# A change to a kernel

A Trainium2 kernel in raw Bass. Each change is traced through the code before it is run; then its result is given, and at the end why.

## The inputs

From the reference program:

~~~python
kernel_name = 'mk_macaron_d1_jaxref_r4_5ff95c'
~~~

The reference program's inputs, by name, type and shape:

~~~text
L0_attn_x: float32 [4, 2048, 256]
L0_attn_W_q: float32 [256, 256]
L0_attn_W_k: float32 [256, 256]
L0_attn_W_v: float32 [256, 256]
L0_attn_W_g: float32 [256, 256]
L0_attn_W_o: float32 [256, 256]
L0_attn_log_decay: float32 [256]
L0_ffn_norm_g: float32 [256]
L0_ffn_norm_b: float32 [256]
L0_ffn_slot_g: float32 [256]
L0_ffn_slot_b: float32 [256]
L0_ffn_scale: float32 [1]
L0_ffn_slot_embeds: float32 [16, 64, 256]
L0_ffn_Wg: float32 [16, 256, 512]
L0_ffn_bg: float32 [16, 512]
L0_ffn_Wu: float32 [16, 256, 512]
L0_ffn_bu: float32 [16, 512]
L0_ffn_Wd: float32 [16, 512, 256]
L0_ffn_bd: float32 [16, 256]
~~~

## The kernel

This version passes the check below. Parts that the changes do not touch are left out, as marked.

~~~python
from contextlib import ExitStack
import concourse.bass as bass
from concourse import mybir
F32 = mybir.dt.float32
F32R = mybir.dt.float32r
ALU = mybir.AluOpType
ACT = mybir.ActivationFunctionType
AX_X = mybir.AxisListType.X
P = 128
B, T, D = 4, 2048, 256
E, S, F = 16, 64, 512
CHUNK = 32
EPS = 1e-5
KD = D // P
KF = F // P
SL = E * S
NSC = SL // P
GT = 4
GN = GT * P
NG = T // GN
BANK = 512
HB = SL // BANK
DMA = 16
class Scope:
# ... lines 25 to 27 left out
    def sb(self, name, shape, dt=F32):
        return self.ctx.enter_context(self.nc.sbuf_tensor(self.tag + name, shape, dt))
    def ps(self, name, shape):
        return self.ctx.enter_context(self.nc.psum_tensor(self.tag + name, shape, F32))
    def sem(self, name):
        self.sems.append(self.nc.alloc_semaphore(self.tag + name))
        return self.sems[-1]
# ... lines 35 to 43 left out
def pool_wait(pool, c, sem, value, col=0):
    pool.wait_ge(sem, value)
    pool.tensor_tensor(c["pool_carrier"][:, col:col + 1], c["minus_half"][:, 0:1], c["minus_half"][:, 0:1], ALU.add)
def setup_stage(nc, c, prm):
    with ExitStack() as ctx:
        al = Scope(nc, ctx, "su_")
# ... lines 50 to 52 left out
        stats, mv = al.sb("stats", [P, NSC, 6]), al.sb("mv", [P, NSC, 2])
        var_eps, rstd = al.sb("var_eps", [P, NSC]), al.sb("rstd", [P, NSC])
        norm_g, norm_b, shifted = al.sb("norm_g", [P, D]), al.sb("norm_b", [P, D]), al.sb("shifted", [P, NSC, D])
        tr = [al.ps(f"tr{i}", [P, BANK]) for i in range(2)]
        loads, const_done, ident_zero = al.sem("loads"), al.sem("const_done"), al.sem("ident_zero")
        stats_done, mv_done, var_done = al.sem("stats_done"), al.sem("mv_done"), al.sem("var_done")
        rstd_done, emb_step, emb_done = al.sem("rstd_done"), al.sem("emb_step"), al.sem("emb_done")
        tr_done, hi_done, lo_done = al.sem("tr_done"), al.sem("hi_done"), al.sem("lo_done")
        bias_tr, bias_done = al.sem("bias_tr"), al.sem("bias_done")
# ... lines 62 to 82 left out
        def _(pool):
            pool.memset(c["ones"][:, :], 1.0).then_inc(const_done, 1)
            pool.memset(c["minus_half"][:, :], -0.5).then_inc(const_done, 1)
            pool.memset(c["ident"][:, :], 0.0).then_inc(ident_zero, 1)
            pool.wait_ge(ident_zero, 1)
            pool.affine_select(out=c["ident"][:, :], in_=c["ident"][:, :], compare_op=ALU.not_equal, fill=1.0,
                               base=0, pattern=[[-1, P]], channel_multiplier=1).then_inc(const_done, 1)
            pool.wait_ge(mv_done, NSC)
            pool.tensor_scalar(var_eps[:, :], mv[:, :, 1], 1.0, EPS, ALU.mult, ALU.add).then_inc(var_done, 1)
            pool.wait_ge(var_done, 1)
            pool.wait_ge(const_done, 3)
            pool.tensor_tensor(rstd[:, :], var_eps[:, :], c["minus_half"][:, 0:NSC], ALU.pow).then_inc(rstd_done, 1)
        @block.vector
        def _(dve):
# ... lines 97 to 99 left out
            for t in range(NSC):
                dve.wait_ge(stats_done, t + 1)
                dve.bn_aggr(mv[:, t, :], stats[:, t, :]).then_inc(mv_done, 1)
            dve.wait_ge(rstd_done, 1)
            dve.wait_ge(mv_done, NSC)
            for t in range(NSC):
                dve.tensor_scalar(emb[:, t, :], emb[:, t, :], mv[:, t, 0:1], rstd[:, t:t + 1],
                                  ALU.subtract, ALU.mult).then_inc(emb_step, 1)
            dve.wait_ge(emb_step, NSC)
            dve.tensor_tensor(emb[:, :, :], emb[:, :, :], slot_g[:, :].unsqueeze(1).to_broadcast([P, NSC, D]),
                              ALU.mult).then_inc(emb_step, 1)
# ... lines 111 to 114 left out
            dve.tensor_scalar(emb[:, :, :], emb[:, :, :], scale[:, 0:1], None, ALU.mult).then_inc(emb_step, 1)
            dve.wait_ge(emb_step, NSC + 3)
            dve.tensor_tensor(shifted[:, :, :], emb[:, :, :], norm_b[:, :].unsqueeze(1).to_broadcast([P, NSC, D]),
                              ALU.mult).then_inc(emb_step, 1)
            dve.tensor_tensor(emb[:, :, :], emb[:, :, :], norm_g[:, :].unsqueeze(1).to_broadcast([P, NSC, D]),
                              ALU.mult).then_inc(emb_done, 1)
            dve.wait_ge(emb_step, NSC + 4)
            dve.tensor_reduce(c["slot_shift"][:, :], shifted[:, :, :], AX_X, ALU.add).then_inc(emb_step, 1)
            for n in range(KD * HB):
                k, h = n // HB, n % HB
                dve.wait_ge(hi_done, n + 1)
                dve.tensor_tensor(c["emb_lo"][:, k, h * BANK:(h + 1) * BANK], tr[n % 2][:, :],
                                  rd(c["emb_hi"][:, k, h * BANK:(h + 1) * BANK]), ALU.subtract).then_inc(lo_done, 1)
        @block.tensor
        def _(pe):
            pe.wait_ge(const_done, 3)
            pe.wait_ge(emb_done, 1)
            for n in range(KD * HB):
# ... lines 133 to 135 left out
                for j in range(BANK // P):
                    mm = pe.transpose(tr[n % 2][:, j * P:(j + 1) * P], emb[:, h * (BANK // P) + j, k * P:(k + 1) * P],
                                      c["ident"][:, :])
                mm.then_inc(tr_done, 1)
            pe.wait_ge(lo_done, KD * HB)
            for i in range(2):
                mm = pe.transpose(tr[0][:, i * E * KF:(i + 1) * E * KF], bias_rows[:, i, :],
                                  c["ident"][0:E * KF, 0:E * KF])
            mm.then_inc(bias_tr, 1)
        @block.scalar
        def _(act):
            for n in range(KD * HB):
                k, h = n // HB, n % HB
                act.wait_ge(tr_done, n + 1)
                act.activation(c["emb_hi"][:, k, h * BANK:(h + 1) * BANK], tr[n % 2][:, :], ACT.Copy).then_inc(hi_done, 1)
            act.wait_ge(bias_tr, 1)
            act.activation(c["biases"][:, :], tr[0][:, 0:2 * E * KF], ACT.Copy).then_inc(bias_done, 1)
def route_stage(nc, c, tag, x_in, slots, neg_row_max, logits_dram, xn_dram):
    with ExitStack() as ctx:
        al = Scope(nc, ctx, tag)
        lt = al.sb("lt", [P, NG, NSC, GN])
        et = al.sb("et", [P, NSC, GN])
        xin = [al.sb(f"xin{i}", [P, GT, D]) for i in range(2)]
        over_chunks = al.sb("over_chunks", [P, GN])
        xT_hi = [al.sb(f"xT_hi{i}", [P, KD, GN], F32R) for i in range(2)]
        xT_lo = [al.sb(f"xT_lo{i}", [P, KD, GN], F32R) for i in range(2)]
        xback = [al.sb(f"xback{i}", [P, GT, D]) for i in range(2)]
        xs_hi = [al.sb(f"xs_hi{i}", [P, D], F32R) for i in range(2)]
        xs_lo = [al.sb(f"xs_lo{i}", [P, D], F32R) for i in range(2)]
        e_hi = [al.sb(f"e_hi{i}", [P, SL], F32R) for i in range(2)]
# ... lines 166 to 172 stand in the diff
        ps_t = [al.ps(f"ps_t{i}", [P, BANK]) for i in range(HB)]
        ps_s = [al.ps(f"ps_s{i}", [P, BANK]) for i in range(KD * HB)]
        x_loaded = [al.sem(f"x_loaded{i}") for i in range(2)]
        xn_stored = [al.sem(f"xn_stored{i}") for i in range(2)]
        xback_loaded = [al.sem(f"xback_loaded{i}") for i in range(2)]
        lt_stored = [al.sem(f"lt_stored{g}") for g in range(NG)]
        stats_done, mv_done, var_done, rstd_done = (al.sem(n) for n in ("stats_done", "mv_done", "var_done", "rstd_done"))
        xn_done, chunk_max, row_tr, row_max_done = (al.sem(n) for n in ("xn_done", "chunk_max", "row_tr", "row_max_done"))
        scaled, slots_done = al.sem("scaled"), al.sem("slots_done")
        xT_tr, xT_hi_done, xT_lo_done = (al.sem(n) for n in ("xT_tr", "xT_hi_done", "xT_lo_done"))
        logit_mm, logit_out, max_done = (al.sem(n) for n in ("logit_mm", "logit_out", "max_done"))
        exp_done, e_tr, e_hi_done, e_lo_done = (al.sem(n) for n in ("exp_done", "e_tr", "e_hi_done", "e_lo_done"))
        xs_hi_done, xs_done, dispatched = (al.sem(n) for n in ("xs_hi_done", "xs_done", "dispatched"))
        tsum_done, inv_done, diag_done = (al.sem(n) for n in ("tsum_done", "inv_done", "diag_done"))
        inv_mm, inv_out = al.sem("inv_mm"), al.sem("inv_out")
# ... lines 188 to 195 left out
        def exp_of(g, fill):
            return et if fill else lt[:, g, :, :]
# ... lines 198 to 200 left out
        def _(sp):
            x_g = x_in.rearrange("b (g p t) d -> (b g) p t d", g=NG, t=GT)
            def load_x(i, par):
                sp.dma_start(xin[par][:, :, :], x_g[i]).then_inc(x_loaded[par], DMA)
            def store_xn(i, par):
                sp.wait_ge(xn_done, i + 1)
                sp.dma_start(xn_dram[i], xin[par][:, :, :]).then_inc(xn_stored[par], DMA)
# ... lines 208 to 218 left out
            def emit(b, fill, drain):
                for g in range(NG):
                    i = b * NG + g
                    par = (g + 1) % 2
                    if drain and (fill or g < NG - 1):
                        load_back(i, par)
                    if fill and not drain and g == NG - 1:
                        sp.wait_ge(xn_stored[0], DMA)
                        sp.dma_start(xback[0][:, :, :], xn_dram[0]).then_inc(xback_loaded[0], DMA)
                    if fill and exists(b, g, 3):
# ... lines 229 to 231 left out
                    if fill and exists(b, g, 2):
                        store_xn(i + 2, g % 2)
                    if fill:
                        sp.wait_ge(logit_out, NSC * (i + 1))
                        sp.dma_start(logits_dram[i], lt[:, g, :, :]).then_inc(lt_stored[g], DMA)
            batches(sp, emit)
            for s in lt_stored:
                sp.wait_ge(s, B * DMA)
            for s in xn_stored:
# ... lines 241 to 263 stand in the diff
        def _(dve):
            for s in (xs_done, tsum_done, scaled, e_lo_done):
                dve.sem_inc(s, 1)
            def token_stats(i, par):
                dve.wait_ge(x_loaded[par], DMA * (i // 2 + 1))
                for t in range(GT):
                    dve.bn_stats(stats[par][:, t, :], xin[par][:, t, :]).then_inc(stats_done, 1)
                dve_wait(dve, c, stats_done, GT * (i + 1))
                for t in range(GT):
                    dve.bn_aggr(mv[par][:, t, :], stats[par][:, t, :]).then_inc(mv_done, 1)
            def transposed_lo(i, par, k):
                dve.wait_ge(xT_hi_done, KD * i + k + 1)
                dve.tensor_tensor(xT_lo[par][:, k, :], ps_t[k][:, :], rd(xT_hi[par][:, k, :]),
                                  ALU.subtract).then_inc(xT_lo_done, 1)
            def logits_out(b, g, i, sc, drain):
                dve.wait_ge(logit_mm, NSC * i + sc + 1)
                if drain:
                    dve.wait_ge(exp_done, NSC * (i - NG) + sc + 1)
# ... lines 282 to 292 left out
            def row_max(g, b, i):
                dve.wait_ge(row_tr, 2 + i)
                dve.tensor_reduce(neg_row_max[:, b, g, :], ps_t[0][:, :].rearrange("p (t s) -> p t s", s=P), AX_X,
                                  ALU.max, negate=True).then_inc(row_max_done, 1)
            def token_parts(j, par, t):
                dve.wait_ge(xs_hi_done, GT * j + t + 1)
                dve.tensor_tensor(xs_lo[t % 2][:, :], xback[par][:, t, :], rd(xs_hi[t % 2][:, :]),
                                  ALU.subtract).then_inc(xs_done, 1)
            def exp_lo(j, t, h):
                n = HB * (GT * j + t) + h
# ... lines 303 to 310 stand in the diff
                for g in range(NG):
                    i = b * NG + g
                    j = i - NG
                    def out(sc):
                        if fill:
                            logits_out(b, g, i, sc, drain)
                            if sc >= 2:
                                over_chunks_max(g, i, sc - 1)
                    nxt = fill and exists(b, g, 1)
                    nxt2 = fill and exists(b, g, 2)
                    def tile(t):
                        if drain:
# ... lines 323 to 337 left out
                    if drain and g == NG - 1:
                        dve.wait_ge(exp_done, NSC * (j + 1))
# ... lines 340 to 344 left out
                        dve.tensor_tensor(diag[:, :, :], c["ident"][:, :].unsqueeze(1).to_broadcast([P, NSC, P]),
                                          inv[:, :].unsqueeze(2).to_broadcast([P, NSC, P]),
                                          ALU.mult).then_inc(diag_done, 1)
# ... lines 348 to 352 left out
                    if fill:
                        over_chunks_max(g, i, NSC - 1)
                        if g == NG - 1:
                            dve.wait_ge(logit_out, NSC * (i + 1))
                            if drain:
                                dve.wait_ge(exp_done, NSC * (j + 1))
# ... lines 359 to 361 left out
                    if drain:
                        if g == NG - 1:
                            dve.wait_ge(dispatched, 1 + GT * (j + 1))
                            dve.wait_ge(inv_out, 1 + HB * b)
                            for k in range(KD):
                                for h in range(HB):
                                    dve.tensor_tensor(
# ... lines 369 to 371 left out
                                        ALU.mult).then_inc(scaled, 1)
            batches(dve, emit)
        @block.scalar
        def _(act):
            def transposed_hi(i, par, k):
                act.wait_ge(xT_tr, KD * i + k + 1)
                act.activation(xT_hi[par][:, k, :], ps_t[k][:, :], ACT.Copy).then_inc(xT_hi_done, 1)
            def exponentials(g, fill, chunks):
                for sc in chunks:
                    act.activation(exp_of(g, fill)[:, sc, :], lt[:, g, sc, :], ACT.Exp, bias=neg_max[:, sc:sc + 1],
                                   accum_out=gsum[:, sc, g:g + 1]).then_inc(exp_done, 1)
# ... lines 383 to 385 left out
            def emit(b, fill, drain):
                for g in range(NG):
                    i = b * NG + g
                    j = i - NG
                    if drain and fill and g > 0:
                        act.wait_ge(e_tr, 1 + HB * GT * j)
                        exponentials(g, True, range(NSC))
                    if fill and exists(b, g, 1):
                        for k in range(KD):
                            transposed_hi(i + 1, (g + 1) % 2, k)
                    if drain:
                        for t in range(GT):
# ... lines 398 to 400 left out
                            act.activation(xs_hi[t % 2][:, :], xback[g % 2][:, t, :], ACT.Copy).then_inc(xs_hi_done, 1)
                            for h in range(HB):
                                act.wait_ge(e_tr, 1 + HB * (GT * j + t) + h + 1)
                                act.activation(e_hi[t % 2][:, h * BANK:(h + 1) * BANK], ps_t[h][:, :],
                                               ACT.Copy).then_inc(e_hi_done, 1)
# ... lines 406 to 412 stand in the diff
                                act.wait_ge(inv_mm, 1 + HB * (b - 1) + h + 1)
                                act.activation(inv_rows[:, h * BANK:(h + 1) * BANK], ps_t[h][:, :],
                                               ACT.Copy).then_inc(inv_out, 1)
                    if fill and g == NG - 1:
                        act.wait_ge(max_done, b + 1)
# ... lines 418 to 422 left out
                        exponentials(0, more, range(NSC))
                    if drain and g == NG - 1:
# ... lines 425 to 432 left out
        def _(pe):
            def transpose_tokens(i, par):
                pe.wait_ge(xn_done, i + 1)
                for k in range(KD):
                    for t in range(GT):
                        mm = pe.transpose(ps_t[k][:, t * P:(t + 1) * P], xin[par][:, t, k * P:(k + 1) * P],
                                          c["ident"][:, :])
                    mm.then_inc(xT_tr, 1)
            def logits(i, par, sc, start_of_phase):
                if sc == 0:
                    pe.wait_ge(xT_lo_done, KD * (i + 1))
                if not (start_of_phase and sc < 2):
                    pe.wait_ge(logit_out, NSC * i + sc - 1)
                cols = slice(sc * P, (sc + 1) * P)
                for k in range(KD):
                    pe.matmul(ps_l[sc % 2][:, :], c["emb_hi"][:, k, cols], xT_hi[par][:, k, :], start=k == 0, stop=False)
                    pe.matmul(ps_l[sc % 2][:, :], c["emb_hi"][:, k, cols], xT_lo[par][:, k, :], start=False, stop=False)
                    mm = pe.matmul(ps_l[sc % 2][:, :], c["emb_lo"][:, k, cols], xT_hi[par][:, k, :],
                                   start=False, stop=k == KD - 1)
                mm.then_inc(logit_mm, 1)
            def transpose_row_max(i):
                pe.wait_ge(chunk_max, (NSC - 1) * (i + 1))
                for t in range(GT):
                    mm = pe.transpose(ps_t[0][:, t * P:(t + 1) * P], over_chunks[:, t * P:(t + 1) * P], c["ident"][:, :])
                mm.then_inc(row_tr, 1)
            def transpose_exp(j, g, t, fill):
                for h in range(HB):
                    for n in range(BANK // P):
                        mm = pe.transpose(ps_t[h][:, n * P:(n + 1) * P],
                                          exp_of(g, fill)[:, h * (BANK // P) + n, t * P:(t + 1) * P], c["ident"][:, :])
                    mm.then_inc(e_tr, 1)
            def dispatch(b, g, j, t):
# ... lines 465 to 470 left out
                for k in range(KD):
                    cols = slice(k * P, (k + 1) * P)
                    for h in range(HB):
                        half = slice(h * BANK, (h + 1) * BANK)
                        pe.matmul(ps_s[k * HB + h][:, :], xs_hi[t % 2][:, cols], e_hi[t % 2][:, half], start=start, stop=False)
                        pe.matmul(ps_s[k * HB + h][:, :], xs_hi[t % 2][:, cols], e_lo[t % 2][:, half], start=False, stop=False)
                    for h in range(HB):
                        half = slice(h * BANK, (h + 1) * BANK)
                        mm = pe.matmul(ps_s[k * HB + h][:, :], xs_lo[t % 2][:, cols], e_hi[t % 2][:, half],
                                       start=False, stop=stop)
                mm.then_inc(dispatched, 1)
# ... lines 482 to 484 left out
            def emit(b, fill, drain):
                for g in range(NG):
# ... lines 487 to 489 left out
                    mm = (lambda sc: logits(i, g % 2, sc, begin)) if fill else (lambda sc: None)
                    nxt = fill and exists(b, g, 1)
                    mm(0)
                    if nxt:
                        pe.wait_ge(xT_lo_done, KD * (i + 1))
                        if not begin:
                            pe.wait_ge(row_max_done, i)
                        if drain:
                            pe.wait_ge(e_lo_done, 1 + HB * GT * j)
                            if g == 0:
                                pe.wait_ge(inv_out, 1 + HB * (b - 1))
# ... lines 501 to 507 stand in the diff
                        else:
                            pe.wait_ge(row_max_done, min(i, LAST + 1))
                            pe.wait_ge(e_lo_done, 1 + HB * GT * j)
                            if g == 0:
                                pe.wait_ge(inv_out, 1 + HB * (b - 1))
                        transpose_exp(j, g, 0, fill)
                    mm(3)
                    mm(4)
                    for t in range(GT):
                        if drain:
                            pe.wait_ge(e_lo_done, 1 + HB * (GT * j + t + 1))
                            if t < GT - 1:
                                transpose_exp(j, g, t + 1, fill)
                            elif g == NG - 1:
                                pe.wait_ge(diag_done, b)
                                for h in range(HB):
# ... lines 524 to 529 stand in the diff
                    if fill:
                        if nxt:
                            pe.wait_ge(xT_lo_done, KD * (i + 2))
                        if drain and g == NG - 1:
                            pe.wait_ge(inv_out, 1 + HB * b)
                        transpose_row_max(i)
            batches(pe, emit)
def expert_stage(nc, c, tag, prm, slots, eout):
    with ExitStack() as ctx:
        al = Scope(nc, ctx, tag)
# ... lines 540 to 554 left out
        gate_up_loaded = [al.sem(f"gate_up_loaded{q}") for q in range(2)]
        down_loaded = [al.sem(f"down_loaded{q}") for q in range(2)]
        bd_loaded = [al.sem(f"bd_loaded{q}") for q in range(2)]
        names = ("gate_up_hi", "gate_lo", "up_lo", "down_hi", "down_lo", "in_hi_done", "in_lo_done", "hidden_mm",
                 "gelu_done", "hidden_out", "h_hi_done", "h_lo_done", "down_mm", "eout_done")
        (gate_up_hi, gate_lo, up_lo, down_hi, down_lo, in_hi_done, in_lo_done, hidden_mm,
         gelu_done, hidden_out, h_hi_done, h_lo_done, down_mm, eout_done) = (al.sem(n) for n in names)
# ... lines 562 to 594 left out
        def _(pool):
            def emit(pair, first):
                for q in range(2):
                    e = 2 * pair + q
                    pool.wait_ge(gate_up_hi, 2 * (e + 1))
                    pool.tensor_tensor(lo["u"][q][:, :, :], raw["u"][q][:, :, :], rd(hi["u"][q][:, :, :]),
                                       ALU.subtract).then_inc(up_lo, 1)
# ... lines 602 to 604 left out
                    pool.tensor_scalar(hi["d"][q][:, :, :], raw["d"][q][:, :, :], 1.0, 0.0, ALU.mult, ALU.add).then_inc(down_hi, 1)
                    pool.wait_ge(down_hi, e + 1)
                    pool.tensor_tensor(lo["d"][q][:, :, :], raw["d"][q][:, :, :], rd(hi["d"][q][:, :, :]),
                                       ALU.subtract).then_inc(down_lo, 1)
            pairs(pool, emit)
        @block.scalar
        def _(act):
            def weights_hi(e, pair, q, first):
# ... lines 613 to 615 left out
                for n in "gu":
                    act.activation(hi[n][q][:, :, :], raw[n][q][:, :, :], ACT.Copy).then_inc(gate_up_hi, 1)
                act.activation(in_hi[q][:, :, :].rearrange("p k (b s) -> p k b s", s=S), slots[:, :, e, :, :],
                               ACT.Copy).then_inc(in_hi_done, 1)
            weights_hi(0, 0, 0, True)
            def emit(pair, first, last):
                for q in range(2):
                    e = 2 * pair + q
                    if not (last and q == 1):
# ... lines 625 to 634 left out
                    act.activation(h_hi[q][:, :, :], gel[q][:, :, :], ACT.Copy).then_inc(h_hi_done, 1)
# ... lines 636 to 640 left out
        def _(dve):
            def parts_lo(e, q):
                dve.wait_ge(gate_up_hi, 2 * e + 1)
                dve.tensor_tensor(lo["g"][q][:, :, :], raw["g"][q][:, :, :], rd(hi["g"][q][:, :, :]),
                                  ALU.subtract).then_inc(gate_lo, 1)
                dve.wait_ge(in_hi_done, e + 1)
                for k in range(KD):
                    last = dve.tensor_tensor(in_lo[q][:, k, :].rearrange("p (b s) -> p b s", s=S), slots[:, k, e, :, :],
# ... lines 649 to 679 left out
        def _(pe):
            def hidden(e, q, first):
# ... lines 682 to 684 left out
                for f in range(KF):
                    if not (first and q == 0):
                        pe.wait_ge(hidden_out, KF * (e - 1) + f + 1)
                    cols = slice(f * P, (f + 1) * P)
                    for i, n in enumerate("gu"):
                        out = ps_h[f][:, i * R:(i + 1) * R]
                        for k in range(KD):
                            pe.matmul(out, hi[n][q][:, k, cols], in_hi[q][:, k, :], start=k == 0, stop=False)
                            pe.matmul(out, hi[n][q][:, k, cols], in_lo[q][:, k, :], start=False, stop=False)
                            mm = pe.matmul(out, lo[n][q][:, k, cols], in_hi[q][:, k, :], start=False, stop=k == KD - 1)
                    mm.then_inc(hidden_mm, 1)
            def down(e, q, first):
# ... lines 697 to 700 left out
                for r in range(R // P):
                    out, rows = ps_o[q][:, r * D:(r + 1) * D], slice(r * P, (r + 1) * P)
                    for f in range(KF):
                        pe.matmul(out, h_hi[q][:, f, rows], hi["d"][q][:, f, :], start=f == 0, stop=False)
                        pe.matmul(out, h_hi[q][:, f, rows], lo["d"][q][:, f, :], start=False, stop=False)
                        mm = pe.matmul(out, h_lo[q][:, f, rows], hi["d"][q][:, f, :], start=False, stop=f == KF - 1)
# ... lines 707 to 716 left out
def combine_stage(nc, c, tag, x_in, x_out, logits_dram, neg_row_max, eout):
    NT = T // P
    W = 2 * D + 2
    LO = D + 2
    BY_POOL = (3, 6)
    BY_DVE = tuple(sc for sc in range(NSC) if sc not in BY_POOL)
    with ExitStack() as ctx:
        al = Scope(nc, ctx, tag)
# ... lines 725 to 727 left out
        xin = [al.sb(f"xin{i}", [P, GT, D]) for i in range(2)]
# ... lines 729 to 814 left out
        def _(dve):
# ... lines 816 to 824 left out
            def finish(n, par, t, first):
# ... lines 826 to 832 left out
                dve.scalar_tensor_tensor(out=xout[par][:, t, :], in0=ps_y[t][:, 0:D], scalar=half_inv[t][:, :],
                                         in1=xin[par][:, t, :], op0=ALU.mult, op1=ALU.add).then_inc(finished, 1)
            def prepare(n, par, done):
                order = ("s0", "s1", "s2", "l0", "s3", "l1", "s4", "l2", "f0", "s5", "s6", "l4", "f1", "s7", "l5", "f2", "l7")
                for what, at in order:
                    if what == "s":
                        shift(n, par, int(at))
                    elif what == "l":
# ... lines 841 to 843 left out
            for sc in range(NSC):
                dve.wait_ge(eo_hi_done, sc + 1)
                dve.tensor_tensor(eo[:, 0, sc, LO:W], eout[:, 0, sc, :], rd(eo[:, 0, sc, 0:D]), ALU.subtract)\
# ... lines 847 to 862 left out
        def _(act):
            def slot_out_hi(b, par, sc):
                act.activation(eo[:, par, sc, 0:D], eout[:, b, sc, :], ACT.Copy).then_inc(eo_hi_done, 1)
            def exponential(n, par, sc):
                act.wait_ge(shifted, NSC * n + sc + 1)
                act.activation(lt[par][:, sc, :], lt[par][:, sc, :], ACT.Exp).then_inc(exp_done, 1)
            def hi_part(n, par, sc, first):
                if sc == 0 and not first:
                    act.wait_ge(mixed, GT * (n - 1))
                act.wait_ge(exp_done, NSC * n + sc + 1)
                act.activation(e_hi[par][:, sc, :], lt[par][:, sc, :], ACT.Copy).then_inc(hi_done, 1)
# ... lines 874 to 894 left out
        def _(pe):
# ... lines 896 to 901 left out
            def mix(b, n, par, bpar, t, first):
# ... lines 903 to 905 left out
                for sc in range(NSC):
# ... lines 907 to 915 left out
                    mm = pe.matmul(ps_y[t][:, 0:LO], e_lo[par][:, sc, tile], eo[:, bpar, sc, 0:LO],
                                   start=False, stop=sc == NSC - 1)
                mm.then_inc(mixed, 1)
# ... lines 919 to 931 left out
def attention_stage(nc, c, tag, prm, x_in, x_out):
    NGR = B * NG
    with ExitStack() as ctx:
        al = Scope(nc, ctx, tag)
# ... lines 936 to 938 left out
        ld, zcol = al.sb("ld", [P, 1]), al.sb("zcol", [P, 6])
        steps, mask = al.sb("steps", [P, P]), al.sb("mask", [P, P])
        xin = [al.sb(f"xin{i}", [P, GT, D]) for i in range(2)]
        xn = [al.sb(f"xn{i}", [P, GT, D]) for i in range(2)]
        base = [al.sb(f"base{i}", [P, GT, D]) for i in range(2)]
# ... lines 944 to 953 stand in the diff
        ps = [al.ps(f"ps{i}", [P, BANK]) for i in range(8)]
        ps_t, ps_q, ps_v, ps_g = ps[0:2], ps[2:4], ps[4:6], ps[6:8]
        def weights_block():
            with ExitStack() as wctx:
                wa = Scope(nc, wctx, tag + "w_")
                loaded, w_tr, hi_done, lo_done = (wa.sem(n) for n in ("loaded", "w_tr", "hi_done", "lo_done"))
                z_step, a_step, steps_done, mask_done = (wa.sem(n) for n in ("z_step", "a_step", "steps_done", "mask_done"))
# ... lines 961 to 969 left out
                def _(pool):
# ... lines 971 to 974 left out
                    pool.affine_select(out=mask[:, :], in_=mask[:, :], compare_op=ALU.is_ge, fill=0.0, base=0,
                                       pattern=[[1, P]], channel_multiplier=-1).then_inc(mask_done, 1)
                    pool.wait_ge(mask_done, 1)
                    pool.affine_select(out=blocks, in_=blocks, compare_op=ALU.is_ge, fill=0.0, base=0,
                                       pattern=[[-CHUNK, P // CHUNK], [0, CHUNK]], channel_multiplier=1).then_inc(mask_done, 1)
                @block.scalar
                def _(act):
# ... lines 982 to 987 left out
                    for n, (w, k) in enumerate(jobs):
                        act.wait_ge(w_tr, n + 1)
                        act.activation(w_hi[w][:, k, :], ps[n][:, 0:D], ACT.Copy).then_inc(hi_done, 1)
                @block.vector
                def _(dve):
                    dve.wait_ge(loaded, 6 * DMA)
                    dve.tensor_scalar(zcol[:, 0:1], ld[:, :], -1.0, 0.0, ALU.mult, ALU.max).then_inc(z_step, 1)
                    dve.wait_ge(z_step, 1)
                    dve.scalar_tensor_tensor(out=zcol[:, 1:2], in0=zcol[:, 0:1], scalar=2.0, in1=ld[:, :],
                                             op0=ALU.mult, op1=ALU.add).then_inc(z_step, 1)
# ... lines 998 to 1000 left out
                    dve.tensor_scalar(zcol[:, 4:5], zcol[:, 5:6], -1.0, None, ALU.mult).then_inc(z_step, 1)
                    dve.wait_ge(steps_done, 1)
                    dve.tensor_scalar(steps[:, :], steps[:, :], 0.0, None, ALU.max).then_inc(z_step, 1)
                    for n, (w, k) in enumerate(jobs):
                        dve.wait_ge(hi_done, n + 1)
                        dve.tensor_tensor(w_lo[w][:, k, :], ps[n][:, 0:D], rd(w_hi[w][:, k, :]), ALU.subtract).then_inc(lo_done, 1)
                @block.tensor
                def _(pe):
                    pe.wait_ge(loaded, 6 * DMA)
                    for n, (w, k) in enumerate(jobs):
                        cols = slice(k * P, (k + 1) * P)
                        for j in range(KD):
                            if w == "m":
                                mm = pe.matmul(ps[n][:, 0:D], w_raw["q"][:, j, cols], w_raw["k"][:, j, :],
                                               start=j == 0, stop=j == KD - 1)
                            else:
                                mm = pe.transpose(ps[n][:, j * P:(j + 1) * P], w_raw[w][:, j, cols], c["ident"][:, :])
                        mm.then_inc(w_tr, 1)
        weights_block()
# ... lines 1020 to 1030 stand in the diff
            emit(1, 1, True, 2)
            with eng.Fori(1, NGR // 2 - 1) as pair:
                for q in range(2):
                    emit(2 * pair + q, q, True, 2)
            emit(NGR - 2, 0, True, 1)
            emit(NGR - 1, 1, True, 0)
        @block.sync
        def _(sp):
            x_g = x_in.rearrange("b (g t p) d -> (b g) p t d", g=NG, t=GT)
            y_g = x_out.rearrange("b (g t p) d -> (b g) p t d", g=NG, t=GT)
            for n in range(2):
                sp.dma_start(xin[n][:, :, :], x_g[n]).then_inc(x_loaded[n], DMA)
            def emit(g, q, before, ahead):
                if ahead == 2:
                    sp.wait_ge(base_done, g + 1)
                    sp.dma_start(xin[q][:, :, :], x_g[g + 2]).then_inc(x_loaded[q], DMA)
                if before:
                    sp.wait_ge(y_done, KD * g)
                    sp.dma_start(y_g[g - 1], xout[1 - q][:, :, :]).then_inc(stored[1 - q], DMA)
            groups(sp, emit)
            sp.wait_ge(y_done, KD * NGR)
# ... lines 1052 to 1055 left out
        def _(pool):
            def norm_scale(g, q):
                pool_wait(pool, c, mv_done, GT * (g + 1))
                pool.tensor_scalar(var_eps[:, :], mv[q][:, :, 1], 1.0, EPS, ALU.mult, ALU.add).then_inc(var_done, 1)
                pool.wait_ge(var_done, g + 1)
                pool.tensor_tensor(rstd[q][:, :], var_eps[:, :], c["minus_half"][:, 0:GT], ALU.pow).then_inc(rstd_done, 1)
            def residual(g, q, first):
                pool.wait_ge(xn_done, g + 1)
                if not first:
                    pool.wait_ge(y_done, KD * (g - 1))
                pool.tensor_tensor(base[q][:, :, :], xin[q][:, :, :], xn[q][:, :, :], ALU.add).then_inc(base_done, 1)
            norm_scale(0, 0)
            residual(0, 0, True)
            def emit(g, q, before, ahead):
                if ahead >= 1:
                    norm_scale(g + 1, 1 - q)
# ... lines 1072 to 1074 left out
        def _(dve):
            def token_stats(g, q):
                dve.wait_ge(x_loaded[q], DMA * (g // 2 + 1))
                for t in range(GT):
                    dve.bn_stats(stats[:, t, :], xin[q][:, t, :]).then_inc(stats_done, 1)
                dve_wait(dve, c, stats_done, GT * (g + 1))
                for t in range(GT):
                    dve.bn_aggr(mv[q][:, t, :], stats[:, t, :]).then_inc(mv_done, 1)
            def normalize(g, q, first):
                dve.wait_ge(rstd_done, g + 1)
                dve.wait_ge(mv_done, GT * (g + 1))
                if not first:
                    dve.wait_ge(xT_tr, KD * (g - 1))
                    dve.wait_ge(base_done, g - 1)
                for t in range(GT):
                    last = dve.tensor_scalar(xn[q][:, t, :], xin[q][:, t, :], mv[q][:, t, 0:1],
                                             rstd[q][:, t:t + 1], ALU.subtract, ALU.mult)
                last.then_inc(xn_done, 1)
            def minus_hi(lo, src, hi, ready, count, done):
                dve.wait_ge(ready, count)
                dve.tensor_tensor(lo, src, rd(hi), ALU.subtract).then_inc(done, 1)
            def tokens_lo(g, q):
                for k in range(KD):
                    minus_hi(xT_lo[q][:, k, :], ps_t[k][:, :], xT_hi[q][:, k, :], xT_hi_done, KD * g + k + 1, xT_lo_done)
            def scores(g):
# ... lines 1100 to 1106 stand in the diff
                    dve.wait_ge(o_mm, KD * g + k + 1)
                    dve.tensor_tensor(o[:, k, :], ps_v[k][:, :], gate[q][:, k, :], ALU.mult).then_inc(o_gated, 1)
            def gated_lo(g):
                for k in range(KD):
                    minus_hi(o_lo[:, k, :], o[:, k, :], o_hi[:, k, :], o_hi_done, KD * g + k + 1, o_lo_done)
            def finish(g, q, first):
# ... lines 1113 to 1115 left out
                for h in range(KD):
                    dve.wait_ge(y_mm, KD * g + h + 1)
                    dve.tensor_tensor(xout[q][:, 2 * h:2 * h + 2, :], ps_t[h][:, :].rearrange("p (t d) -> p t d", d=D),
                                      base[q][:, 2 * h:2 * h + 2, :], ALU.add).then_inc(y_done, 1)
            for s in stored:
                dve.sem_inc(s, 1)
            token_stats(0, 0)
            normalize(0, 0, True)
            tokens_lo(0, 0)
# ... lines 1125 to 1132 stand in the diff
                    gated(g - 1, 1 - q)
# ... lines 1134 to 1142 stand in the diff
            groups(dve, emit)
            gated(NGR - 1, 1)
            gated_lo(NGR - 1)
            finish(NGR - 1, 1, False)
        @block.scalar
        def _(act):
            def tokens_hi(g, q):
# ... lines 1150 to 1155 stand in the diff
                    act.activation(o_hi[:, k, :], o[:, k, :], ACT.Copy).then_inc(o_hi_done, 1)
            tokens_hi(0, 0)
# ... lines 1158 to 1164 stand in the diff
                    act.wait_ge(gate_mm, KD * g + k + 1)
                    act.activation(gate[q][:, k, :], ps_g[k][:, :], ACT.Sigmoid).then_inc(gate_done, 1)
                if ahead >= 1:
# ... lines 1168 to 1177 stand in the diff
        def _(pe):
            def three(out, a_hi, a_lo, b_hi, b_lo, start, stop):
                pe.matmul(out, a_hi, b_hi, start=start, stop=False)
                pe.matmul(out, a_hi, b_lo, start=False, stop=False)
                return pe.matmul(out, a_lo, b_hi, start=False, stop=stop)
            def transpose_tokens(g, q):
                pe.wait_ge(xn_done, g + 1)
                for k in range(KD):
                    for t in range(GT):
                        mm = pe.transpose(ps_t[k][:, t * P:(t + 1) * P], xn[q][:, t, k * P:(k + 1) * P], c["ident"][:, :])
                    mm.then_inc(xT_tr, 1)
            def project(banks, w, q, done):
                for m in range(KD):
                    cols = slice(m * P, (m + 1) * P)
                    for k in range(KD):
                        mm = three(banks[m][:, :], w_hi[w][:, k, cols], w_lo[w][:, k, cols],
                                   xT_hi[q][:, k, :], xT_lo[q][:, k, :], k == 0, k == KD - 1)
                    mm.then_inc(done, 1)
            def rows(banks, a_hi, a_lo, w, done):
                for t in range(GT):
                    out = banks[t // 2][:, (t % 2) * D:(t % 2 + 1) * D]
                    for k in range(KD):
                        mm = three(out, a_hi[:, k, t * P:(t + 1) * P], a_lo[:, k, t * P:(t + 1) * P],
                                   w_hi[w][:, k, :], w_lo[w][:, k, :], k == 0, k == KD - 1)
# ... lines 1202 to 1219 stand in the diff
                    pe.wait_ge(s_masked, g)
                project(ps_g, "g", q, gate_mm)
                if ahead >= 1:
# ... lines 1223 to 1228 stand in the diff
                rows(ps_v, xT_hi[q], xT_lo[q], "v", v_mm)
                if before:
# ... lines 1231 to 1244 stand in the diff
            pe.wait_ge(o_lo_done, KD * NGR)
            pe.wait_ge(y_done, KD * (NGR - 1))
            rows(ps_t, o_hi, o_lo, "o", y_mm)
def feed_forward(nc, c, tag, prm, x_in, x_out, scratch):
    with ExitStack() as ctx:
        neg_row_max = ctx.enter_context(nc.sbuf_tensor(tag + "neg_row_max", [P, B, NG, GT], F32))
        with nc.sbuf_tensor(tag + "slots", [P, KD, E, B, S], F32) as slots:
# ... lines 1252 to 1255 left out
def macaron_kernel(nc, prm, out):
    with ExitStack() as ctx:
        al = Scope(nc, ctx, "")
        c = {n: al.sb(n, [P, w]) for n, w in (("ident", P), ("ones", P), ("minus_half", 8), ("dve_carrier", 1), ("pool_carrier", 2),
# ... lines 1260 to 1262 left out
        scratch = {"logits": nc.dram_tensor("logits", (B * NG, P, NSC, GN), F32, kind="Internal").ap(),
# ... lines 1264 to 1290 left out
~~~

## The check

Each version is built for the chip and then run in the instruction-level simulator with its race detector on. The run must end, and the outputs must be finite and agree with the reference within bounds. A version can fail by a data race, a semaphore race, a deadlock, NaN or inf, wrong values, a read of memory that it has not written, or a refusal by the build. The simulator fills memory that was never written with NaN and refuses most reads of bytes that still belong to an earlier tile.

## Change 1, to the kernel above

~~~diff
--- before.py
+++ after.py
@@ -166,7 +166,7 @@
         e_lo = [al.sb(f"e_lo{i}", [P, SL], F32R) for i in range(2)]
         diag, inv_rows = al.sb("diag", [P, NSC, P]), al.sb("inv_rows", [P, SL])
         stats, mv = [al.sb(f"stats{i}", [P, GT, 6]) for i in range(2)], [al.sb(f"mv{i}", [P, GT, 2]) for i in range(2)]
-        var_eps, rstd = al.sb("var_eps", [P, GT]), [al.sb(f"rstd{i}", [P, GT]) for i in range(2)]
+        var_eps, rstd = [al.sb(f"var_eps{i}", [P, GT]) for i in range(2)], [al.sb(f"rstd{i}", [P, GT]) for i in range(2)]
         gmax, neg_max = al.sb("gmax", [P, NSC, NG]), al.sb("neg_max", [P, NSC])
         gsum, tsum, inv = al.sb("gsum", [P, NSC, NG]), al.sb("tsum", [P, NSC]), al.sb("inv", [P, NSC])
         ps_l = [al.ps(f"ps_l{i}", [P, BANK]) for i in range(2)]
@@ -241,23 +241,25 @@
                 sp.wait_ge(s, B * NG // 2 * DMA)
         @block.gpsimd
         def _(pool):
-            def normalize(i, par):
+            def norm_scale(i, par):
                 pool_wait(pool, c, mv_done, GT * (i + 1))
-                pool.tensor_scalar(var_eps[:, :], mv[par][:, :, 1], 1.0 + EPS, EPS * EPS,
+                pool.tensor_scalar(var_eps[par][:, :], mv[par][:, :, 1], 1.0 + EPS, EPS * EPS,
                                    ALU.mult, ALU.add).then_inc(var_done, 1)
                 pool.wait_ge(var_done, i + 1)
-                pool.tensor_tensor(rstd[par][:, :], var_eps[:, :], c["minus_half"][:, 0:GT],
+                pool.tensor_tensor(rstd[par][:, :], var_eps[par][:, :], c["minus_half"][:, 0:GT],
                                    ALU.pow).then_inc(rstd_done, 1)
+            def normalize(i, par):
                 pool_wait(pool, c, rstd_done, i + 1, 1)
                 for t in range(GT):
                     last = pool.tensor_scalar(xin[par][:, t, :], xin[par][:, t, :], mv[par][:, t, 0:1],
                                               rstd[par][:, t:t + 1], ALU.subtract, ALU.mult)
                 last.then_inc(xn_done, 1)
-            normalize(0, 0)
-            normalize(1, 1)
+            norm_scale(0, 0)
+            norm_scale(1, 1)
             def emit(b, fill, drain):
                 for g in range(NG):
                     if fill and exists(b, g, 2):
+                        norm_scale(b * NG + g + 2, g % 2)
                         normalize(b * NG + g + 2, g % 2)
             batches(pool, emit)
         @block.vector
@@ -303,8 +305,17 @@
                 dve.wait_ge(e_hi_done, n + 1)
                 dve.tensor_tensor(e_lo[t % 2][:, h * BANK:(h + 1) * BANK], ps_t[h][:, :],
                                   rd(e_hi[t % 2][:, h * BANK:(h + 1) * BANK]), ALU.subtract).then_inc(e_lo_done, 1)
+            def normalize(i):
+                dve.wait_ge(rstd_done, i + 1)
+                dve.wait_ge(mv_done, GT * (i + 1))
+                for t in range(GT):
+                    last = dve.tensor_scalar(xin[i][:, t, :], xin[i][:, t, :], mv[i][:, t, 0:1],
+                                             rstd[i][:, t:t + 1], ALU.subtract, ALU.mult)
+                last.then_inc(xn_done, 1)
             token_stats(0, 0)
             token_stats(1, 1)
+            normalize(0)
+            normalize(1)
             for k in range(KD):
                 transposed_lo(0, 0, k)
             def emit(b, fill, drain):
@@ -406,7 +417,7 @@
                             if not fill and g < NG - 1:
                                 if t == 0:
                                     act.wait_ge(lt_stored[g + 1], DMA * B)
-                                exponentials(g + 1, False, range(t * NSC // GT, (t + 1) * NSC // GT))
+                                exponentials(g + 1, False, range(3 * t, min(3 * t + 3, NSC)))
                         if g == NG - 1:
                             act.wait_ge(scaled, 1 + KD * HB * (b - 1))
                             for h in range(HB):
@@ -501,7 +512,7 @@
                         transpose_tokens(i + 1, (g + 1) % 2)
                     mm(1)
                     mm(2)
-                    if drain:
+                    if drain and (fill or g == 0):
                         pe.wait_ge(exp_done, NSC * (j + 1))
                         if nxt:
                             pe.wait_ge(xT_lo_done, KD * (i + 2))
@@ -524,6 +535,9 @@
                                     pe.matmul(ps_t[h][:, :], c["ones"][:, :],
                                               diag[:, h * (BANK // P):(h + 1) * (BANK // P), :],
                                               start=True, stop=True).then_inc(inv_mm, 1)
+                            elif not fill:
+                                pe.wait_ge(exp_done, NSC * (j + 2))
+                                transpose_exp(j + 1, g + 1, 0, False)
                             dispatch(b, g, j, t)
                         if t < NSC - 5:
                             mm(5 + t)
@@ -944,10 +958,10 @@
         xout = [al.sb(f"xout{i}", [P, GT, D]) for i in range(2)]
         xT_hi = [al.sb(f"xT_hi{i}", [P, KD, GN], F32R) for i in range(2)]
         xT_lo = [al.sb(f"xT_lo{i}", [P, KD, GN], F32R) for i in range(2)]
-        qT_hi, qT_lo = al.sb("qT_hi", [P, KD, GN], F32R), al.sb("qT_lo", [P, KD, GN], F32R)
-        v_hi, v_lo = al.sb("v_hi", [P, GT, D], F32R), al.sb("v_lo", [P, GT, D], F32R)
+        xT = [al.sb(f"xT{i}", [P, KD, GN]) for i in range(2)]
+        qT, v = al.sb("qT", [P, KD, GN]), al.sb("v", [P, GT, D])
         gate = [al.sb(f"gate{i}", [P, KD, GN]) for i in range(2)]
-        sc, s_hi, s_lo = al.sb("sc", [P, GT, P]), al.sb("s_hi", [P, GT, P], F32R), al.sb("s_lo", [P, GT, P], F32R)
+        sc = al.sb("sc", [P, GT, P])
         o, o_hi, o_lo = al.sb("o", [P, KD, GN]), al.sb("o_hi", [P, KD, GN], F32R), al.sb("o_lo", [P, KD, GN], F32R)
         stats, mv = al.sb("stats", [P, GT, 6]), [al.sb(f"mv{i}", [P, GT, 2]) for i in range(2)]
         var_eps, rstd = al.sb("var_eps", [P, GT]), [al.sb(f"rstd{i}", [P, GT]) for i in range(2)]
@@ -1020,11 +1034,11 @@
         x_loaded = [al.sem(f"x_loaded{i}") for i in range(2)]
         stored = [al.sem(f"stored{i}") for i in range(2)]
         names = ("stats_done", "mv_done", "var_done", "rstd_done", "xn_done", "base_done", "xT_tr", "xT_hi_done",
-                 "xT_lo_done", "q_mm", "q_hi_done", "q_lo_done", "gate_mm", "gate_done", "v_mm", "v_hi_done", "v_lo_done",
-                 "s_mm", "s_masked", "s_hi_done", "s_lo_done", "o_mm", "o_gated", "o_hi_done", "o_lo_done", "y_mm", "y_done")
+                 "xT_lo_done", "xT_out", "q_mm", "q_out", "gate_mm", "gate_done", "v_mm", "v_out",
+                 "s_mm", "s_masked", "o_mm", "o_gated", "o_hi_done", "o_lo_done", "y_mm", "y_done")
         (stats_done, mv_done, var_done, rstd_done, xn_done, base_done, xT_tr, xT_hi_done,
-         xT_lo_done, q_mm, q_hi_done, q_lo_done, gate_mm, gate_done, v_mm, v_hi_done, v_lo_done,
-         s_mm, s_masked, s_hi_done, s_lo_done, o_mm, o_gated, o_hi_done, o_lo_done, y_mm, y_done) = (al.sem(n) for n in names)
+         xT_lo_done, xT_out, q_mm, q_out, gate_mm, gate_done, v_mm, v_out,
+         s_mm, s_masked, o_mm, o_gated, o_hi_done, o_lo_done, y_mm, y_done) = (al.sem(n) for n in names)
         block = ctx.enter_context(nc.Block())
         def groups(eng, emit):
             emit(0, 0, False, 2)
@@ -1100,7 +1114,6 @@
                 dve.wait_ge(s_mm, g + 1)
                 dve.tensor_tensor(sc[:, :, :], ps_g[0][:, :].rearrange("p (t n) -> p t n", n=P),
                                   mask[:, :].unsqueeze(1).to_broadcast([P, GT, P]), ALU.mult).then_inc(s_masked, 1)
-                minus_hi(s_lo[:, :, :], sc[:, :, :], s_hi[:, :, :], s_hi_done, g + 1, s_lo_done)
             def gated(g, q):
                 dve.wait_ge(gate_done, KD * (g + 1))
                 for k in range(KD):
@@ -1125,8 +1138,6 @@
             def emit(g, q, before, ahead):
                 if ahead >= 1:
                     token_stats(g + 1, 1 - q)
-                for k in range(KD):
-                    minus_hi(qT_lo[:, k, :], ps_q[k][:, :], qT_hi[:, k, :], q_hi_done, KD * g + k + 1, q_lo_done)
                 if ahead >= 1:
                     normalize(g + 1, 1 - q, not before)
                 if before:
@@ -1134,9 +1145,6 @@
                     gated_lo(g - 1)
                 if ahead >= 1:
                     tokens_lo(g + 1, 1 - q)
-                for h in range(KD):
-                    minus_hi(v_lo[:, 2 * h:2 * h + 2, :], ps_v[h][:, :].rearrange("p (t d) -> p t d", d=D),
-                             v_hi[:, 2 * h:2 * h + 2, :], v_hi_done, KD * g + h + 1, v_lo_done)
                 if before:
                     finish(g - 1, 1 - q, isinstance(g, int) and g <= 2)
                 scores(g)
@@ -1150,6 +1158,8 @@
                 for k in range(KD):
                     act.wait_ge(xT_tr, KD * g + k + 1)
                     act.activation(xT_hi[q][:, k, :], ps_t[k][:, :], ACT.Copy).then_inc(xT_hi_done, 1)
+                for k in range(KD):
+                    act.activation(xT[q][:, k, :], ps_t[k][:, :], ACT.Copy).then_inc(xT_out, 1)
             def gated_hi(g):
                 for k in range(KD):
                     act.wait_ge(o_gated, KD * g + k + 1)
@@ -1158,7 +1168,7 @@
             def emit(g, q, before, ahead):
                 for k in range(KD):
                     act.wait_ge(q_mm, KD * g + k + 1)
-                    act.activation(qT_hi[:, k, :], ps_q[k][:, :], ACT.Copy).then_inc(q_hi_done, 1)
+                    act.activation(qT[:, k, :], ps_q[k][:, :], ACT.Copy).then_inc(q_out, 1)
                 if before:
                     gated_hi(g - 1)
                 for k in range(KD):
@@ -1168,10 +1178,8 @@
                     tokens_hi(g + 1, 1 - q)
                 for h in range(KD):
                     act.wait_ge(v_mm, KD * g + h + 1)
-                    act.activation(v_hi[:, 2 * h:2 * h + 2, :], ps_v[h][:, :].rearrange("p (t d) -> p t d", d=D),
-                                   ACT.Copy).then_inc(v_hi_done, 1)
-                act.wait_ge(s_masked, g + 1)
-                act.activation(s_hi[:, :, :], sc[:, :, :], ACT.Copy).then_inc(s_hi_done, 1)
+                    act.activation(v[:, 2 * h:2 * h + 2, :], ps_v[h][:, :].rearrange("p (t d) -> p t d", d=D),
+                                   ACT.Copy).then_inc(v_out, 1)
             groups(act, emit)
             gated_hi(NGR - 1)
         @block.tensor
@@ -1202,18 +1210,17 @@
                     if t % 2:
                         mm.then_inc(done, 1)
             def mix_values(g):
-                pe.wait_ge(s_lo_done, g + 1)
-                pe.wait_ge(v_lo_done, KD * (g + 1))
+                pe.wait_ge(s_masked, g + 1)
+                pe.wait_ge(v_out, KD * (g + 1))
                 for k in range(KD):
                     cols = slice(k * P, (k + 1) * P)
                     for t in range(GT):
-                        mm = three(ps_v[k][:, t * P:(t + 1) * P], v_hi[:, t, cols], v_lo[:, t, cols],
-                                   s_hi[:, t, :], s_lo[:, t, :], True, True)
+                        mm = pe.matmul(ps_v[k][:, t * P:(t + 1) * P], v[:, t, cols], sc[:, t, :], start=True, stop=True)
                     mm.then_inc(o_mm, 1)
             transpose_tokens(0, 0)
             def emit(g, q, before, ahead):
                 pe.wait_ge(xT_lo_done, KD * (g + 1))
-                pe.wait_ge(q_lo_done, KD * g)
+                pe.wait_ge(q_out, KD * g)
                 project(ps_q, "m", q, q_mm)
                 if before:
                     mix_values(g - 1)
@@ -1223,6 +1230,7 @@
                     if before:
                         if not (isinstance(g, int) and g == 1):
                             pe.wait_ge(y_done, KD * (g - 1))
+                    pe.wait_ge(xT_out, KD * (g + 1))
                     transpose_tokens(g + 1, 1 - q)
                 if before:
                     pe.wait_ge(o_gated, KD * g)
@@ -1231,14 +1239,16 @@
                     pe.wait_ge(o_lo_done, KD * g)
                     if ahead >= 1:
                         pe.wait_ge(xT_lo_done, KD * (g + 2))
+                        pe.wait_ge(xT_out, KD * (g + 2))
                     rows(ps_t, o_hi, o_lo, "o", y_mm)
                 pe.wait_ge(gate_done, KD * (g + 1))
-                pe.wait_ge(q_lo_done, KD * (g + 1))
+                pe.wait_ge(q_out, KD * (g + 1))
+                pe.wait_ge(xT_out, KD * (g + 1))
                 for t in range(GT):
                     cols = slice(t * P, (t + 1) * P)
                     for k in range(KD):
-                        mm = three(ps_g[0][:, cols], xT_hi[q][:, k, cols], xT_lo[q][:, k, cols],
-                                   qT_hi[:, k, cols], qT_lo[:, k, cols], k == 0, k == KD - 1)
+                        mm = pe.matmul(ps_g[0][:, cols], xT[q][:, k, cols], qT[:, k, cols],
+                                       start=k == 0, stop=k == KD - 1)
                 mm.then_inc(s_mm, 1)
             groups(pe, emit)
             mix_values(NGR - 1)
~~~

### Trace

1. Hunks in order.
- Route buffers: `var_eps` becomes two tiles of [P, 4], 16 bytes more per partition.
- Pool: `normalize` splits into `norm_scale` and `normalize`. Groups 0 and 1 get only `norm_scale` on Pool.
- Vector: a new `normalize(0)` and `normalize(1)` touch `xin`, `mv`, `rstd` and `xn_done`.
- Scalar drain-only: exponential chunks go three per tile instead of two.
- Tensor: in a drain-only batch, tile 0 of group g+1 is transposed before the last dispatch of group g.
- Attention: the hi/lo pairs of q, v and s become plain `qT`, `v`, `sc`. A plain `xT[2]` is added. Semaphores `xT_out`, `q_out`, `v_out` replace the older ones. The score and value products become fp32 matmuls.

2. Does the route start block? Vector runs `token_stats(0,0)` and `token_stats(1,1)`, so `mv_done` reaches 8 before it asks for anything from Pool. Pool `norm_scale(0)` wants 4 and `norm_scale(1)` wants 8, giving `rstd_done` 1 and 2. Vector waits for `rstd_done` 1, then 2. Every arrow points forward, so the start does not block.

3. Vector reads `mv` and `rstd` as pointer scalars. The VectorE page of the Trainium skill warns that a same-engine read after write needs a semaphore. `dve.wait_ge(mv_done, GT * (i + 1))` covers `mv`, and the `rstd_done` wait covers Pool's write. `bn_stats` read `xin` before the in-place write, and `mv_done` of the same group follows `stats_done` of it.

4. Can Pool overwrite `rstd[0]` too early? `norm_scale(2)` waits for `mv_done` 12. Those increments come from `token_stats(2)`, which waits for `x_loaded[0]` at 32 and sits after `normalize(1)` on Vector's strict FIFO. Group 3 likewise uses slot 1 after `mv_done` 16. The two `var_eps` tiles are each rewritten two groups later, by Pool itself, past a newer `mv_done`.

5. `xn_done` now has two incrementing engines. Vector gives values 1 and 2. Pool's first increment, for group 2, follows the `mv_done` 12 wait, hence Vector's two. A wait for 1 or 2 can therefore only be met by Vector, and 3 onward only by Pool. The semaphore is still unambiguous.

6. Exponential chunks, NSC = 8: t=0 gives 0..2, t=1 gives 3..5, t=2 gives 6 and 7, t=3 gives `range(9, 8)`, which is empty. All eight chunks run once, and `exp_done` still rises by 8 per group.

7. Drain-only tensor path, first trip g=0: `g == 0` admits the old block, with the waits on `exp_done`, `row_max_done`, `e_lo_done` and `inv_out`, then tile 0. At t=3, `e_lo_done` at 1+2*(4j+4) shows both `ps_t` banks read out. Then `exp_done` 8*(j+2) is awaited. Scalar finished chunks 6 and 7 of g+1 at t=2, after an `e_tr` already posted by then. No cycle forms.

At g=1 the block is skipped, and its `row_max_done` and `inv_out` waits had already been met at g=0. At g=3, t=3 the `elif g == NG - 1` arm takes the diagonal path, so `g + 1` never reaches 4.

8. Does the early transpose let `e_hi[0]` of g+1 be overwritten under a reader? Its last reader is dispatch t=2, issued before the new transpose. Tiles t and t+1 already use that same distance. Scalar's own guard is in left-out lines 398 to 400. Tensor matmuls complete in program order, and dispatch 2 precedes the transpose whose `e_tr` releases the write, so the order holds without those lines.

9. Attention space: per partition `qT_lo` 4 KiB, `v_lo` 4 KiB and two score tiles of 2 KiB go, and two `xT` tiles of 4 KiB come. The net falls by 4 KiB.

10. Operand types: `xT`, `qT`, `v`, `sc` are all F32, so no product mixes F32 with F32R. The weights block already names plain `w_raw` operands in a matmul. Outputs are 128 columns of fp32 inside one bank.

11. Writers before first reads. `xT[0]` is written in `tokens_hi(0, 0)`, and scores wait for `xT_out` KD*(g+1), which is 2 at g=0. `qT` waits for `q_out` 2. `mix_values(0)` waits for `s_masked` 1 and `v_out` 2. At the last group, `mix_values(31)` wants `s_masked` 32 and `v_out` 64, both reached since NGR = 32.

12. Overwrites. `qT` at g is written after `q_mm` of g, whose matmuls follow the scores of g-1 on Tensor. `v` at g follows `v_mm` of g, behind `mix_values(g-1)`. `sc` at g follows `s_mm` g+1, also behind it. `xT[1-q]` for g+1 follows `xT_tr` of g+1, behind the scores of g-1 that last read that slot.

13. Bank `ps_t` has a new reader. `transpose_tokens(g+1)` waits for `xT_out` KD*(g+1), and `xT_lo_done` of g is met at the top of `emit`. `rows(ps_t, ...)` waits for both at KD*(g+2). With ahead 0 no new transposes occurred, and group NGR-2 had waited for the final count. The removed Scalar wait on `s_masked` guarded only `sc`, which Scalar no longer reads.

14. Do Scalar's `xT` copy and Vector's `tokens_lo` touch one bank unordered? Yes: Vector may read `ps_t[0]` after `xT_hi_done`, while Scalar, two copies on, reads `ps_t[0]` again. Both are reads, so no data changes. The PSUM page of the Trainium skill says that two engines reading one bank and quadrant together collide on silicon, which is a real hazard. At the start the order hi0, hi1, xT0, xT1 staggers the two: Vector tends to be on bank 1 while Scalar is on bank 0. In steady state Vector may arrive later and overlap. Whether the check reports read against read is not settled by the printed lines.

15. Does the new wait deadlock? `rows` in group g needs `xT_out` of g+1, given by Scalar after `gated_hi(g-1)` and the gate copies. Those need only `o_mm`, `q_mm` and `gate_mm`, all issued earlier on Tensor. No cycle.

16. Weighing: values, counts, slots and types agree everywhere traced. The single open place is the read-read overlap on `ps_t`, possible on some schedules only and harmless to the data in a model that races writes. The riskiest new access is the `xT` copy out of `ps_t`. Its conflict with a later Tensor write is closed by `pe.wait_ge(xT_out, KD * (g + 2))`. The forecast is a pass, with a bank conflict as the main alternative.

Verdict before the run: it passes the check (chance of passing: 66 in 100).

### Result

The version failed with a data race.

~~~text
PsumBankConflict: PSUM bank conflict (core 0): Activation READ(at_ps0) and the earlier DVE READ(at_ps0) both use PSUM bank 0, partitions 0-31, and nothing orders them: the earlier instruction is DVE instruction #1277 and engine Activation is only synchronized with DVE instructions through #1276.
Prior Instruction I-10165 : DVE TensorTensor wait:S[at_xT_hi_done]>=1 out=[dt.float32r@at_xT_lo0_set:[[1024, 128], [1, 512]]] in=[dt.float32@at_ps0_set:[[512, 128], [1, 512]], dt.float32@at_xT_hi0_set:[[1024, 128], [1, 512]]] op=AluOpType.subtract  update:S[at_xT_lo_done]++1
Current Instruction I-10457 : ACT Activation out=[dt.float32@at_xT0_set:[[1024, 128], [1, 512]]] in=[dt.float32@at_ps0_set:[[512, 128], [1, 512]], 0, 1, 0] func=ActivationFunctionType.Copy  update:S[at_xT_out]++1
~~~

## Trying a fix

Step 14 found this. Activation's `xT[0]` copy and DVE #1277, the `xT_lo[0]` subtraction, read bank 0 of `at_ps0`; Activation is synchronized only through #1276. `tokens_hi` must wait, per bank, for `xT_lo_done`, so both banks are ordered in every group.

~~~diff
--- before.py
+++ after.py
@@ -1160,4 +1160,5 @@
                     act.activation(xT_hi[q][:, k, :], ps_t[k][:, :], ACT.Copy).then_inc(xT_hi_done, 1)
                 for k in range(KD):
+                    act.wait_ge(xT_lo_done, KD * g + k + 1)
                     act.activation(xT[q][:, k, :], ps_t[k][:, :], ACT.Copy).then_inc(xT_out, 1)
             def gated_hi(g):
~~~

Each bank is now read in the order hi copy, subtraction, plain copy, and Tensor's `xT_out` waits cover the last read. The new risk is a cycle, but Vector's `tokens_lo(g + 1)` needs only the hi copies, `gated_hi(g - 1)` and earlier gate copies, all ahead of the new wait on Scalar. No count or buffer changes. A hidden fault later in attention remains possible, yet the traced counts agree, so a pass is expected. Chance of passing: 87 in 100.

The patched version passed the check.

The run confirms that the wait removes the reported conflict, and the check finds no second fault; the patched version was not run on a chip. The wait cures the fault by an order: each plain copy now follows Vector's subtraction on the same bank, and so Vector's earlier work too. Vector waiting for `xT_out` before it subtracts would also serve. The forecast's "needs only the hi copies" is too narrow: `tokens_lo(g + 1)` also stands behind Vector's waits on `x_loaded`, `rstd_done` and `o_mm`.

## Why change 1 failed

The deciding rule is on the PSUM page of the Trainium skill: two engines may not touch one bank and quadrant together, reads against reads included.

Before the change, Scalar read each bank once and Vector followed behind `xT_hi_done`; Scalar's next use was for a new transpose, which Tensor held behind `xT_lo_done`.

On a chip an overlap would harm: the page measures `PSUM_COLLISION` and wrong data for a ScalarE read with a VectorE read. How often these two instructions overlap is not run.

The trace in hindsight. Step 14 found the exact pair and then let it go: "Both are reads, so no data changes" and "Whether the check reports read against read is not settled". The first is false on the PSUM page, which measured wrong data for colliding readers. The second speaks of the check alone; the page's rule, which the step itself cites, already called for an order, "reads against reads included".

The stagger argument took likely timing for order. The printed `tokens_hi` had no wait between the hi copies and the `xT` copies, so no line made Scalar follow Vector's first subtraction. The patched version has that wait.

Step 16 repeated the error with "harmless to the data". Its statement that the wait on Tensor closes the `xT` copy's conflict with a later Tensor write is true, but that wait does not order the copy against Vector. Step 13 likewise tested the new reader against Tensor alone.

Step 15's "Those need only `o_mm`, `q_mm` and `gate_mm`" is too narrow: `gated_hi(g - 1)` waits for `o_gated`, which Vector posts in `gated(g - 1)`, behind its own waits on `x_loaded` and `rstd_done`. The run that passed shows no deadlock, so its conclusion stands.

The step 9 total, a net fall of 4 KiB, recounts correctly. Step 11 miscounts: `NG` is 2048 / 512 = 4, so `NGR = B * NG` is 16 and not 32. The last call is `mix_values(15)`, which wants `s_masked` 16 and `v_out` 32. Both are reached, so its conclusion stands.

To carry over. When a change adds an access to a PSUM bank, look for a wait, or a chain of waits, that orders it against every other engine's reads and writes of that bank and quadrant. Two reads by different engines conflict too, and expected timing is no order.
